# A change to a kernel

A Trainium2 kernel in raw Bass. Each change is traced through the code before it is run; then its result is given, and at the end why.

## The inputs

The reference program's inputs, by name, type and shape:

~~~text
L0_attn_x: float32 [1, 1024, 256]
L0_attn_w_qkv: float32 [256, 768]
L0_attn_w_g: float32 [256, 256]
L0_attn_w_proj: float32 [256, 256]
L0_attn_gn_weight: float32 [256]
L0_attn_gn_bias: float32 [256]
L0_ffn_gate_w: float32 [256, 768]
L0_ffn_up_w: float32 [256, 768]
L0_ffn_down_w: float32 [768, 256]
L0_ffn_gate_scale: float32 [768]
L0_ffn_up_scale: float32 [768]
L0_ffn_down_scale: float32 [256]
~~~

## The kernel

This version passes the check below. Parts that the changes do not touch are left out, as marked.

~~~python
from contextlib import ExitStack
import numpy as np
import concourse.bass as bass
from concourse import mybir
F32, F32R, F16, U32 = mybir.dt.float32, mybir.dt.float32r, mybir.dt.float16, mybir.dt.uint32
ALU = mybir.AluOpType
ACT = mybir.ActivationFunctionType
AX = mybir.AxisListType
P = 128
T, C, I = 1024, 256, 768
H, D = 16, 16
NT = T // P
KC = C // P
NI = I // P
TH = 4
GT = TH * P
NG = NT // TH
HG = 4
EPS = 1e-5
EXP_BITS, HALF_BIT = 0x7F800000, 0x00400000
LIFT = 2.0 ** 20
GRID_MIN = 1.5 * 2.0 ** -6 * LIFT
W_SCALE = 1.125 * 2.0 ** 119
H_SCALE = 2.0 ** -90
F_SCALE = 2.0 ** -60
GRID_SLOTS = 4
CUTS = [0, 128, 384, 512, 768]
PIECES = [(m, a, b) for a, b in zip(CUTS, CUTS[1:]) for m in ("gate", "up")] + [("down", 0, 3), ("down", 3, 6)]
PRODUCTS = ([(g, i) for g in range(NG) for i in range(3)] + [(g, 3) for g in range(NG)]
            + [(g, i) for g in range(NG) for i in range(4, NI)]
            + [(g, i) for g in range(NG, 2 * NG) for i in range(NI)])
PIECES_NEEDED = [2, 4, 4, 6, 8, 8]
REST_ON_POOL = [0, 1, 2, 6, 8, 11]
FUSE_SLOTS = 4
SG_SLOTS = 4
WARM_UP = 5
def rests(n):
    on_pool = sum(j < n for j in REST_ON_POOL)
    return n - on_pool, on_pool
# ... lines 40 to 47 left out
    scale = dim_scale[None, :] ** (pos[:, None] / f(512.0))
# ... lines 49 to 63 left out
def macaron(nc, x, w_qkv, w_g, w_proj, gn_w, gn_b, gate_w, up_w, down_w, gate_s, up_s, down_s,
            rotation_t, mask_t, out):
    with ExitStack() as ctx:
        def sb(name, shape, dt=F32):
            return ctx.enter_context(nc.sbuf_tensor(name, shape, dt))
        def sem(name):
            return ctx.enter_context(nc.semaphore(name))
# ... lines 71 to 73 left out
        grid = sb("grid", [P, GRID_SLOTS, KC * 384])
# ... lines 75 to 119 left out
        raws = {m: raw[:, i * KC * I:(i + 1) * KC * I] for i, m in enumerate(("gate", "up", "down"))}
# ... lines 121 to 125 left out
        v_own = [v2[:, b].rearrange("p (a e) w -> p a (e w)", e=2).rearrange("p a (u w) -> p a u w", w=D)[:, :, 0::3]
                 for b in range(2)]
        def piece(base, q):
            m, a, b = PIECES[q]
            if m == "down":
                return base[:, a * C:b * C].rearrange("p (k n) -> p k n", k=b - a)
            return base.rearrange("p (k n) -> p k n", k=KC)[:, :, a:b]
        def packed(ring, q):
            m, a, b = PIECES[q]
            k, n = (b - a, C) if m == "down" else (KC, b - a)
            return ring[:, q % GRID_SLOTS, 0:k * n].rearrange("p (k n) -> p k n", k=k)
        bank = [ctx.enter_context(nc.psum_tensor(f"bank{i}", [P, 512], F32)) for i in range(8)]
# ... lines 138 to 144 left out
        b_gn = [bank[7]] * (NT - 2) + [bank[6], bank[0]]
        x_in = [sem(f"x_in{n}") for n in range(3)]
        mask_in, rows_in, ds_in = sem("mask_in"), sem("rows_in"), sem("ds_in")
        raw_in = [sem(f"raw_in{q}") for q in range(len(PIECES))]
        wqkv_in, wg_in, wp_in, early_in, late_in, stored = (
            sem(n) for n in ("wqkv_in", "wg_in", "wp_in", "early_in", "late_in", "stored"))
        lifted, exp_done, added, sub_done, w_ready = (
            sem(n) for n in ("lifted", "exp_done", "added", "sub_done", "w_ready"))
        shift_done, h_act = sem("shift_done"), sem("h_act")
        vec_turned, vec_done, ds_done, const_done, v_zero = (
            sem(n) for n in ("vec_turned", "vec_done", "ds_done", "const_done", "v_zero"))
        stats_done, aggr_done, ve_done, rstd_done, h_done, turned = (
            sem(n) for n in ("stats_done", "aggr_done", "ve_done", "rstd_done", "h_done", "turned"))
        hhi_done, hlo_done, gate_done, up_done, silu_done, fuse_done, fhi_done, flo_dve = (
# ... lines 159 to 179 left out
        def _(sp):
            x_dram = x.rearrange("b (g t p) c -> (b g) p t c", g=NG, p=P)
            out_dram = out.rearrange("b (t p) c -> (b t) p c", p=P)
            w_dram = {"gate": gate_w.rearrange("(k p) n -> p k n", p=P), "up": up_w.rearrange("(k p) n -> p k n", p=P),
                      "down": down_w.rearrange("(k p) n -> p k n", p=P)}
            def load_piece(q):
                m, a, b = PIECES[q]
                src = w_dram[m][:, a:b, :] if m == "down" else w_dram[m][:, :, a:b]
                sp.dma_start(piece(raws[m], q), src).then_inc(raw_in[q], 16)
            load_piece(0)
            sp.dma_start(xt[:, 0:2, :], x_dram[0][:, 0:2, :]).then_inc(x_in[0], 16)
            sp.dma_start(xt[:, 2:TH, :], x_dram[0][:, 2:TH, :]).then_inc(x_in[1], 16)
            load_piece(1)
            load_piece(2)
            load_piece(3)
            sp.dma_start(msk[:, :], mask_t).then_inc(mask_in, 16)
            for src, at, n in ((gate_s, 0, NI), (up_s, NI, NI), (gn_w, 2 * NI, KC), (gn_b, 2 * NI + KC, KC)):
                sp.dma_start(rows[at:at + n, :], src.rearrange("(i p) -> i p", p=P)).then_inc(rows_in, 16)
            sp.dma_start(xt[:, TH:NT, :], x_dram[1]).then_inc(x_in[2], 16)
            for q in range(4, len(PIECES)):
                load_piece(q)
            sp.dma_start(ds[:, :], down_s.partition_broadcast(P)).then_inc(ds_in, 16)
            sp.dma_start(wqkv[:, :, :], w_qkv.rearrange("(k p) n -> p k n", p=P)).then_inc(wqkv_in, 16)
            sp.dma_start(wg[:, :, :], w_g.rearrange("(k p) n -> p k n", p=P)).then_inc(wg_in, 16)
            sp.dma_start(wp[:, :, :], w_proj.rearrange("(k p) n -> p k n", p=P)).then_inc(wp_in, 16)
            table = rotation_t.rearrange("(t p) c -> p t c", p=P)
            sp.wait_ge(sub_done, len(PIECES) - 2)
            sp.dma_start(rotation[:, 0:early, :], table[:, 0:early, :]).then_inc(early_in, 16)
            sp.wait_ge(sub_done, len(PIECES))
            sp.dma_start(rotation[:, early:NT, :], table[:, early:NT, :]).then_inc(late_in, 16)
            for t in range(NT):
                sp.wait_ge(out_done, t + 1)
                sp.dma_start(out_dram[t], xt[:, t, :]).then_inc(stored, 16)
            sp.wait_ge(stored, 16 * NT)
        @block.gpsimd
        def _(pool):
            def roots(i):
                a, b = root_groups[i]
                pool.wait_ge(aggr_done, b)
                pool.tensor_scalar(ve[:, a:b], mv[:, a:b, 1], EPS, None, ALU.add).then_inc(ve_done, 1)
                pool.wait_ge(ve_done, i + 1)
                pool.tensor_tensor(rstd[:, a:b], ve[:, a:b], neg_half[:, 0:b - a], ALU.pow).then_inc(rstd_done, 1)
            def rest_f(j):
                pool.wait_ge(fhi_done, j + 1)
                g, i = PRODUCTS[j]
                pool.tensor_tensor(flo[:, g % NG, i, :], fuse[:, j % FUSE_SLOTS, :], fhi[:, g % NG, i, :].bitcast(F32),
                                   ALU.subtract).then_inc(flo_pool, 1)
            def add_down(t):
                pool.wait_ge(yd_done, t + 1)
                pool.tensor_tensor(x1[:, t, :], yd[:, t % 2, :], xt[:, t, :], ALU.add).then_inc(x1_done, 1)
            def group_roots(c):
                pool.wait_ge(gvar_done, c + 1)
                if c >= 1:
                    pool.wait_ge(grstd_done, c)
                pool.tensor_scalar(gve[:, :], gvar[:, :], 1.0 / D, EPS, ALU.mult, ALU.add).then_inc(gve_done, 1)
                pool.wait_ge(gve_done, c + 1)
                if c >= 2:
                    pool.wait_ge(gn_done, c - 1)
                pool.tensor_tensor(grstd[:, c % 2], gve[:, :], neg_half[:, :], ALU.pow).then_inc(grstd_done, 1)
            def add_state(c):
                pool.wait_ge(kvm_done, c + 1)
                if c >= 2:
                    pool.wait_ge(state_done, c - 1)
                    pool.wait_ge(gn_done, c - 1)
                pool.wait_ge(y_half, KC * c)
                pool.tensor_tensor(state[:, (c + 1) % 2], state[:, c % 2], kvm[:, :, :], ALU.add).then_inc(state_done, 1)
            pool.memset(neg_half[:, :], -0.5).then_inc(const_done, 1)
            pool.memset(v2[:, :, :, :], 0.0).then_inc(v_zero, 1)
            pool.wait_ge(const_done, 1)
            roots(0)
            roots(1)
            for n in range(0, 3):
                rest_f(n)
            rest_f(6)
            rest_f(8)
            add_down(0)
            add_down(1)
            roots(2)
            rest_f(11)
            add_down(2)
# ... lines 260 to 276 left out
            group_roots(NT - 2)
            group_roots(NT - 1)
            roots(NG + NT + 2)
            roots(NG + NT + 3)
        @block.scalar
        def _(act):
            def lift(q):
                act.wait_ge(raw_in[q], 16)
                if q >= GRID_SLOTS:
                    act.wait_ge(w_ready, q - GRID_SLOTS + 1)
                nc.scalar.activation(packed(grid, q), piece(raws[PIECES[q][0]], q), ACT.Copy,
                                     scale=LIFT).then_inc(lifted, 1)
            def to_weights(q):
                act.wait_ge(sub_done, q + 1)
                nc.scalar.activation(piece(wr[PIECES[q][0]][:, :], q), packed(grid, q), ACT.Copy,
                                     scale=-W_SCALE).then_inc(w_ready, 1)
            def norm_act(n):
                act.wait_ge(shift_done, n // TH + 1)
                if n >= TH:
                    act.wait_ge(turned, n - TH + 1)
                nc.scalar.activation(h[:, n % TH, :], xt[:, n, :], ACT.Identity, scale=rstd[:, n:n + 1],
                                     bias=shift[:, n:n + 1]).then_inc(h_act, 1)
            def split_h(g, k):
                act.wait_ge(turned, (g if g < NG else g + NG) * TH + TH)
                if g >= NG:
                    act.wait_ge(up_done, NG * NI)
                nc.scalar.activation(hhi[:, k, g % NG, :], turn[g][k][:, :], ACT.Copy, scale=H_SCALE).then_inc(hhi_done, 1)
            def silu(j):
                if j == 0:
                    act.wait_ge(vec_done, 3)
                act.wait_ge(gate_done, j + 1)
                if j >= 2:
                    act.wait_ge(fuse_done, j - 1)
                i = PRODUCTS[j][1]
                nc.scalar.activation(gact[:, j % 2, :], pairs[j // (NG * NI)][j % 2][0][:, :], ACT.Silu,
                                     scale=gate_col[:, i:i + 1]).then_inc(silu_done, 1)
            def split_f(j):
                act.wait_ge(fuse_done, j + 1)
                if j >= NG * NI:
                    act.wait_ge(down_done, NT)
                g, i = PRODUCTS[j]
                nc.scalar.activation(fhi[:, g % NG, i, :], fuse[:, j % FUSE_SLOTS, :], ACT.Copy).then_inc(fhi_done, 1)
            def copy_h2(c):
                act.wait_ge(turned, NT + c + 1)
# ... lines 321 to 323 left out
                nc.scalar.activation(h2[:, c % 2, :, :], b_turn[:, 0:C].rearrange("p (k t) -> p k t", k=KC),
                                     ACT.Copy).then_inc(h2_done, 1)
            def copy_v(c):
                act.wait_ge(vg_done, c + 1)
# ... lines 328 to 332 left out
                nc.scalar.activation(v_own[c % 2], b_vg[:, 0:C].rearrange("p (a e w) -> p a e w", e=2, w=D),
                                     ACT.Copy).then_inc(v_done, 1)
                if c >= SG_SLOTS:
                    act.wait_ge(go_done, c - SG_SLOTS + 1)
                nc.scalar.activation(sg[:, c % SG_SLOTS, :, :], b_vg[:, C:2 * C].rearrange("p (k t) -> p k t", k=KC),
                                     ACT.Silu).then_inc(sg_done, 1)
            def copy_qk(c):
# ... lines 340 to 347 left out
                if c >= 1:
                    act.wait_ge(y_half, KC * c)
                nc.scalar.activation(qT[:, :, :], q_src, ACT.Copy).then_inc(qT_copied, 1)
            def copy_y(c):
                act.wait_ge(y_half, KC * (c + 1))
                if c >= 2:
                    act.wait_ge(y_turned, c - 1)
                nc.scalar.activation(yT[:, c % 2, :, :], b_y.rearrange("p (k t) -> p k t", k=KC),
                                     ACT.Copy).then_inc(yT_done, 1)
            def square(c):
                act.wait_ge(gd_done, c + 1)
# ... lines 359 to 365 left out
                for k in range(KC):
                    last = nc.scalar.activation(ga[:, k, :], b_gn[c][:, C + k * P:C + (k + 1) * P], ACT.Identity,
                                                scale=gnw_col[:, k:k + 1], bias=gnb_col[:, k:k + 1])
                last.then_inc(ga_done, 1)
            act.wait_ge(const_done, 1)
            nc.scalar.activation(warm[:, :], neg_half[:, 0:1], ACT.Silu)
            lift(0)
            to_weights(0)
            lift(1)
            lift(2)
            norm_act(0)
            norm_act(2)
            to_weights(1)
            lift(3)
            split_h(0, 0)
            split_h(0, 1)
            to_weights(2)
            lift(4)
            to_weights(3)
            silu(0)
            lift(5)
            lift(6)
            norm_act(4)
            norm_act(6)
            silu(1)
            lift(7)
            split_h(1, 0)
            split_h(1, 1)
            to_weights(4)
            silu(2)
            split_f(0)
            split_f(1)
            to_weights(5)
            silu(3)
            lift(8)
            split_f(2)
            silu(4)
            to_weights(6)
            split_f(3)
            silu(5)
            lift(9)
            to_weights(7)
            split_f(4)
            silu(6)
            split_f(5)
            silu(7)
            split_f(6)
            to_weights(8)
            silu(8)
            split_f(7)
            split_f(8)
            silu(9)
            to_weights(9)
            silu(10)
            split_f(9)
            split_f(10)
            silu(11)
            split_f(11)
            copy_h2(0)
# ... lines 425 to 463 left out
                if j > j0 + NI:
                    split_f(j - 1)
            split_f(j0 + 2 * NI - 1)
        @block.vector
        def _(dve):
            def grid_step(q):
                dve.wait_ge(lifted, q + 1)
                dve.tensor_scalar(packed(grid, q).bitcast(U32), packed(grid, q).bitcast(U32),
                                  EXP_BITS, HALF_BIT, ALU.bitwise_and, ALU.bitwise_or).then_inc(exp_done, 1)
            def grid_add(q):
                dve.wait_ge(exp_done, q + 1)
                w = piece(raws[PIECES[q][0]], q)
                dve.scalar_tensor_tensor(out=w, in0=packed(grid, q), scalar=GRID_MIN, in1=w,
                                         op0=ALU.max, op1=ALU.add).then_inc(added, 1)
            def grid_sub(q):
                dve.wait_ge(added, q + 1)
                dve.scalar_tensor_tensor(out=packed(grid, q), in0=packed(grid, q), scalar=GRID_MIN,
                                         in1=piece(raws[PIECES[q][0]], q),
                                         op0=ALU.max, op1=ALU.subtract).then_inc(sub_done, 1)
            def shift_rows(g):
                a, b = root_groups[g]
                dve.wait_ge(rstd_done, g + 1)
                dve.scalar_tensor_tensor(out=shift[:, a:b], in0=mv[:, a:b, 0], scalar=-1.0, in1=rstd[:, a:b],
                                         op0=ALU.mult, op1=ALU.mult).then_inc(shift_done, 1)
            def tile_stats(n):
                if n < NT:
                    dve.wait_ge(x_in[min(n // 2, 2)], 16)
                elif n < 2 * NT:
                    dve.wait_ge(x1_done, n - NT + 1)
                else:
                    dve.wait_ge(x2_done, n - 2 * NT + 1)
                src = xt if n < NT else x1
                dve.bn_stats(stats[:, n, :], src[:, n % NT, :]).then_inc(stats_done, 1)
            def mean_var(n):
                dve.wait_ge(stats_done, n + 1)
                dve.bn_aggr(mv[:, n, :], stats[:, n, :]).then_inc(aggr_done, 1)
            def norm_stats(a, b):
                for n in range(a, b):
                    tile_stats(n)
                for n in range(a, b):
                    mean_var(n)
            def turned_vectors():
                dve.wait_ge(vec_turned, 1)
                dve.tensor_scalar(vec[:, 0:NI], bank[7][:, 0:NI], 1.0 / (W_SCALE * H_SCALE), None,
                                  ALU.mult).then_inc(vec_done, 1)
                dve.tensor_scalar(vec[:, NI:2 * NI], bank[7][:, NI:2 * NI], F_SCALE / (W_SCALE * H_SCALE), None,
                                  ALU.mult).then_inc(vec_done, 1)
                dve.tensor_copy(vec[:, 2 * NI:], bank[7][:, 2 * NI:2 * NI + 2 * KC]).then_inc(vec_done, 1)
            def half_scale():
                dve.wait_ge(ds_in, 16)
                dve.tensor_scalar(ds[:, :], ds[:, :], 0.5 / (W_SCALE * F_SCALE), None, ALU.mult).then_inc(ds_done, 1)
            def norm_tile(n):
                dve.wait_ge(rstd_done, roots_until(n))
                if n >= TH:
                    dve.wait_ge(turned, n - TH + 1)
                src = xt if n < NT else x1
                dve.tensor_scalar(h[:, n % TH, :], src[:, n % NT, :], mv[:, n, 0:1], rstd[:, n:n + 1],
                                  ALU.subtract, ALU.mult).then_inc(h_done, 1)
            def norm(a, b):
                for n in range(a, b):
                    norm_tile(n)
            def rest_h(g, k):
                dve.wait_ge(hhi_done, KC * g + k + 1)
                if g >= NG:
                    dve.wait_ge(up_done, NG * NI)
                dve.scalar_tensor_tensor(out=hlo[:, k, g % NG, :], in0=turn[g][k][:, :], scalar=H_SCALE,
                                         in1=hhi[:, k, g % NG, :].bitcast(F32), op0=ALU.mult,
                                         op1=ALU.subtract).then_inc(hlo_done, 1)
            def fuse_up(j):
                dve.wait_ge(up_done, j + 1)
                dve.wait_ge(silu_done, j + 1)
                if j == 0:
                    dve.wait_ge(vec_done, 3)
                last = j - FUSE_SLOTS
                if last >= 0:
                    if last in REST_ON_POOL:
                        dve.wait_ge(flo_pool, rests(last + 1)[1])
                    else:
                        dve.wait_ge(flo_dve, rests(last + 1)[0])
                i = PRODUCTS[j][1]
                dve.scalar_tensor_tensor(out=fuse[:, j % FUSE_SLOTS, :], in0=pairs[j // (NG * NI)][j % 2][1][:, :], scalar=up_col[:, i:i + 1],
                                         in1=gact[:, j % 2, :], op0=ALU.mult, op1=ALU.mult).then_inc(fuse_done, 1)
            def rest_f(j):
                dve.wait_ge(fhi_done, j + 1)
                if j >= NG * NI:
                    dve.wait_ge(down_done, NT)
                g, i = PRODUCTS[j]
                dve.tensor_tensor(flo[:, g % NG, i, :], fuse[:, j % FUSE_SLOTS, :], fhi[:, g % NG, i, :].bitcast(F32),
                                  ALU.subtract).then_inc(flo_dve, 1)
            def scale_down(d):
                dve.wait_ge(down_done, d + 1)
                if d == 0:
                    dve.wait_ge(ds_done, 1)
                if 2 <= d < NT + 2:
                    dve.wait_ge(x1_done, min(d - 1, NT))
                dve.tensor_tensor(yd[:, d % 2, :], downs[d][:, 0:C], ds[:, :], ALU.mult).then_inc(yd_done, 1)
            def add_down(d):
                dve.wait_ge(yd_done, d + 1)
                dve.tensor_tensor(xt[:, d - NT, :], yd[:, d % 2, :], x1[:, d - NT, :], ALU.add).then_inc(out_done, 1)
# ... lines 563 to 574 left out
            def rotate(c):
# ... lines 576 to 583 left out
                dve.tensor_tensor(ro[:, :, 1], rc2[:, :, 1], rs2[:, :, 0], ALU.add).then_inc(rot_done, 1)
            def mask_scores(c, r):
                dve.wait_ge(sc_done, c + 1)
                if c >= 1:
                    dve.wait_ge(y_half, KC * c)
                dve.tensor_tensor(sc[:, r].rearrange("p k m t -> p (k m) t"),
                                  b_sc[r][:, :].rearrange("p (g t) -> p g t", t=P),
                                  causal.unsqueeze(1).to_broadcast([P, 2 * KC, P]), ALU.mult).then_inc(sc_masked, 1)
            def mask_kv(c):
                dve.wait_ge(kv_done, c + 1)
                if c >= 2:
                    dve.wait_ge(state_done, c - 1)
                dst = kvm[:, :, :] if c else state[:, 1]
                dve.tensor_tensor(dst, b_kv.rearrange("p (k d) -> p k d", k=KC),
                                  own.unsqueeze(1).to_broadcast([P, KC, P]), ALU.mult).then_inc(kvm_done, 1)
            def per_head(t):
                return t.rearrange("p (h d) -> p h d", h=H)
            def group_mean(c):
                dve.wait_ge(y_turned, c + 1)
                if c >= 1:
                    dve.wait_ge(gd_done, c)
                dve.tensor_reduce(gsum[:, :], per_head(b_turned_y[c][:, 0:C]), AX.X, ALU.add).then_inc(gsum_done, 1)
                dve.wait_ge(gsum_done, c + 1)
                if c >= 2:
                    dve.wait_ge(gn_done, c - 1)
                dve.scalar_tensor_tensor(out=per_head(gd[:, c % 2]), in0=gsum[:, :].unsqueeze(2).to_broadcast([P, H, D]),
                                         scalar=-1.0 / D, in1=per_head(b_turned_y[c][:, 0:C]),
                                         op0=ALU.mult, op1=ALU.add).then_inc(gd_done, 1)
            def group_var(c):
                dve.wait_ge(gsq_done, c + 1)
                if c >= 1:
                    dve.wait_ge(gve_done, c)
                dve.tensor_reduce(gvar[:, :], per_head(gsq[:, :]), AX.X, ALU.add).then_inc(gvar_done, 1)
            def group_norm(c):
                dve.wait_ge(grstd_done, c + 1)
                if c >= 1:
                    dve.wait_ge(gn_turned, c)
                dve.tensor_tensor(per_head(gn[:, :]), per_head(gd[:, c % 2]),
                                  grstd[:, c % 2].unsqueeze(2).to_broadcast([P, H, D]), ALU.mult).then_inc(gn_done, 1)
            def gated(c):
                dve.wait_ge(ga_done, c + 1)
                dve.wait_ge(sg_done, c + 1)
                if c >= 1:
                    dve.wait_ge(proj_done, c)
                dve.tensor_tensor(go[:, :, :], ga[:, :, :], sg[:, c % SG_SLOTS, :, :], ALU.mult).then_inc(go_done, 1)
            def add_proj(c):
                dve.wait_ge(proj_done, c + 1)
                dve.tensor_tensor(x1[:, c, :], b_gn[c][:, C:2 * C], x1[:, c, :], ALU.add).then_inc(x2_done, 1)
            grid_step(0)
            grid_add(0)
            grid_sub(0)
            tile_stats(0)
            tile_stats(1)
            mean_var(0)
            tile_stats(2)
            mean_var(1)
            tile_stats(3)
            mean_var(2)
            mean_var(3)
            grid_step(1)
            grid_add(1)
            grid_sub(1)
            shift_rows(0)
            norm_tile(1)
            norm_tile(3)
            grid_step(2)
            grid_add(2)
            turned_vectors()
            rest_h(0, 0)
            rest_h(0, 1)
            grid_sub(2)
            grid_step(3)
            grid_add(3)
            grid_sub(3)
            for n in range(4, 8):
                tile_stats(n)
            for n in range(4, 8):
                mean_var(n)
            fuse_up(0)
            grid_step(4)
            grid_add(4)
            grid_sub(4)
            shift_rows(1)
            norm_tile(5)
            norm_tile(7)
            fuse_up(1)
            rest_h(1, 0)
            rest_h(1, 1)
            grid_step(5)
            grid_add(5)
            grid_sub(5)
            fuse_up(2)
            grid_step(6)
            grid_add(6)
            grid_sub(6)
            fuse_up(3)
            grid_step(7)
            grid_add(7)
            fuse_up(4)
            grid_sub(7)
            half_scale()
            fuse_up(5)
            grid_step(8)
            rest_f(3)
            fuse_up(6)
            grid_add(8)
            rest_f(4)
            fuse_up(7)
            grid_sub(8)
            rest_f(5)
            fuse_up(8)
            grid_step(9)
            grid_add(9)
            grid_sub(9)
            rest_f(7)
            fuse_up(9)
            fuse_up(10)
            rest_f(9)
            scale_down(0)
            rest_f(10)
# ... lines 704 to 718 left out
            scale_down(5)
            scale_down(6)
            norm_tile(NT + 2)
            scale_down(7)
            for c in range(NT - 1):
                if c >= 2:
                    group_mean(c - 2)
                    group_var(c - 2)
                rotate_parts(c + 1)
                mask_kv(c)
                mask_scores(c, 0)
                mask_scores(c, 1)
                if c >= 3:
                    add_proj(c - 3)
                if c == NT - 2:
                    norm_stats(2 * NT + TH - 1, 2 * NT + TH)
                if c >= 2:
                    group_norm(c - 2)
                mask_scores(c, 2)
                mask_scores(c, 3)
                if c == NT - 2:
                    norm(2 * NT, 2 * NT + TH - 1)
                rotate(c + 1)
                if c + 3 < NT:
                    norm_stats(NT + c + 3, NT + c + 4)
                elif c == NT - 3:
                    norm_stats(2 * NT, 2 * NT + TH - 1)
                else:
                    norm_tile(2 * NT + TH - 1)
                if c >= 2:
                    gated(c - 2)
                if c + 3 < NT:
                    norm(NT + c + 3, NT + c + 4)
            c, j0 = NT - 1, NG * NI
            group_mean(c - 2)
            group_var(c - 2)
            group_mean(c - 1)
            mask_scores(c, 0)
            mask_scores(c, 1)
            group_var(c - 1)
            add_proj(c - 3)
            mask_scores(c, 2)
            mask_scores(c, 3)
            rest_h(2, 0)
            group_norm(c - 2)
            rest_h(2, 1)
            group_mean(c)
            gated(c - 2)
            group_norm(c - 1)
            group_var(c)
            fuse_up(j0)
            gated(c - 1)
            add_proj(c - 2)
            rest_f(j0)
            fuse_up(j0 + 1)
            norm_stats(2 * NT + TH, 2 * NT + TH + 1)
            group_norm(c)
            add_proj(c - 1)
            norm_stats(2 * NT + TH + 1, 2 * NT + TH + 2)
            gated(c)
            rest_f(j0 + 1)
            fuse_up(j0 + 2)
            add_proj(c)
            norm_stats(3 * NT - 2, 3 * NT)
            norm(2 * NT + TH, 3 * NT - 2)
            fuse_up(j0 + 3)
            rest_f(j0 + 2)
            norm(3 * NT - 2, 3 * NT)
            rest_f(j0 + 3)
            fuse_up(j0 + 4)
            rest_f(j0 + 4)
            fuse_up(j0 + 5)
            rest_h(3, 0)
            rest_h(3, 1)
            rest_f(j0 + 5)
            for i in range(NI):
                fuse_up(j0 + NI + i)
                if i:
                    rest_f(j0 + NI + i - 1)
                if i in (0, 1):
# ... lines 799 to 807 left out
        def _(pe):
            def keep_busy(n):
                for _ in range(n):
                    pe.matmul(bank[6][:, 0:C], zeros[:, 0:P], zeros[:, 0:C], start=True, stop=True)
            def turn_h(g):
                n0 = (g if g < NG else g + NG) * TH
                if g == 1:
                    pe.wait_ge(hlo_done, KC)
                if g == 2:
                    pe.wait_ge(rs_done, NT)
                    pe.wait_ge(sg_done, NT)
                if g == 3:
                    pe.wait_ge(gd_done, NT)
                    pe.wait_ge(x2_done, NT - 1)
                for t in range(TH):
                    if g < NG and t % 2 == 0:
                        pe.wait_ge(h_act, g * TH // 2 + t // 2 + 1)
                    else:
                        pe.wait_ge(h_done, normed_until(n0 + t))
                    for k in range(KC):
                        mm = pe.transpose(turn[g][k][:, t * P:(t + 1) * P], h[:, (n0 + t) % TH, k * P:(k + 1) * P], ident)
                    mm.then_inc(turned, 1)
            def first_gate_up():
                pe.wait_ge(hhi_done, KC)
                for half in (hhi, hlo):
                    if half is hlo:
                        pe.wait_ge(hlo_done, KC)
                    for m in ("gate", "up"):
                        pe.wait_ge(w_ready, 1 if m == "gate" else PIECES_NEEDED[0])
                        for k in range(KC):
                            mm = pe.matmul(pairs[0][0][m == "up"][:, :], wr[m][:, k * I:k * I + P], half[:, k, 0, :],
# ... lines 839 to 841 left out
            def gate_up(j, parts=("gate", "up")):
                g, i = PRODUCTS[j]
                if g < NG:
                    pe.wait_ge(w_ready, PIECES_NEEDED[i])
                if i == 0:
                    pe.wait_ge(hhi_done, KC * (g + 1))
                if j >= 2:
                    pe.wait_ge(silu_done, j - 1)
                    pe.wait_ge(fuse_done, j - 1)
                if j == NG * NI:
                    pe.wait_ge(hlo_done, KC * (NG + 1))
                elif j == NG * NI + 1:
                    pe.wait_ge(sc_masked, HG * NT)
                for m in parts:
                    dst = pairs[g // NG][j % 2][m == "up"]
                    for half in (hhi, hlo):
                        if half is hlo:
                            pe.wait_ge(hlo_done, KC * (g + 1))
                        for k in range(KC):
                            mm = pe.matmul(dst[:, :], wr[m][:, k * I + i * P:k * I + (i + 1) * P], half[:, k, g % NG, :],
                                           start=(k == 0 and half is hhi), stop=(k == KC - 1 and half is hlo))
                    mm.then_inc(gate_done if m == "gate" else up_done, 1)
            def down(d, first=0, last=NI):
                g, t = divmod(d, TH)
                n = products_until(g, last - 1)
                pe.wait_ge(flo_dve, rests(n)[0])
                pe.wait_ge(flo_pool, rests(n)[1])
                if d == 0:
                    pe.wait_ge(w_ready, len(PIECES) - 1 if last <= NI // 2 else len(PIECES))
                if first == 0:
                    if d == 1:
                        pe.wait_ge(vec_done, 3)
                    elif 2 <= d < NT or NT + 2 <= d < NT + 6:
                        pe.wait_ge(yd_done, d - 1)
                    elif d == NT:
                        pe.wait_ge(gd_done, NT - 1)
                        pe.wait_ge(x2_done, NT - 2)
                    elif d == NT + 1:
                        pe.wait_ge(x2_done, NT)
                    elif d >= NT + 6:
                        pe.wait_ge(hlo_done, 2 * NG * KC)
                for i in range(first, last):
                    for half in (fhi, flo):
                        mm = pe.matmul(downs[d][:, 0:C], half[:, g % NG, i, t * P:(t + 1) * P],
                                       wr["down"][:, i * C:(i + 1) * C],
                                       start=(i == 0 and half is fhi), stop=(i == NI - 1 and half is flo))
                if last == NI:
                    mm.then_inc(down_done, 1)
# ... lines 890 to 924 left out
            def turn_qk(c):
                pe.wait_ge(rot_done, 2 * (c + 1))
                if c == 0:
                    pe.wait_ge(fuse_done, NG * NI)
                else:
                    pe.wait_ge(sc_masked, HG * (c - 1) + 1)
                for a in range(2 * KC):
                    mm = pe.transpose(b_qkT[:, a * P:(a + 1) * P], rot[:, c % 2, a * P:(a + 1) * P], ident)
                mm.then_inc(qk_turned, 1)
# ... lines 934 to 948 left out
            def values(c, k):
                if k == 0:
                    pe.wait_ge(v_done, c + 1)
                    if c < NT - 1:
                        pe.wait_ge(kvm_done, c + 1)
                    if c >= 1:
                        pe.wait_ge(yT_done, c)
                        pe.wait_ge(qT_copied, c + 1)
                    if c >= 2:
                        pe.wait_ge(state_done, c - 1)
                if c >= 1:
                    pe.matmul(b_y[:, k * P:(k + 1) * P], state[:, c % 2, k, :], qT[:, k, :], start=True, stop=False,
                              skip_group_check=True)
                for r in range(HG):
                    pe.wait_ge(sc_masked, c * HG + r + 1)
                    for m in range(2):
                        hd = (k * HG + r) * 2 + m
                        mm = pe.matmul(b_y[r * 2 * D:(r + 1) * 2 * D, k * P:(k + 1) * P], v2[:, c % 2, hd, :],
                                       sc[:, r, k, m, :], start=(c == 0 and m == 0), stop=(m == 1), skip_group_check=True)
                mm.then_inc(y_half, 1)
# ... lines 969 to 980 left out
            def turn_y(c):
# ... lines 982 to 984 left out
                elif c == NT - 1:
                    pe.wait_ge(sc_masked, HG * NT)
                elif c == NT - 2:
                    pe.wait_ge(gd_done, c)
# ... lines 989 to 997 left out
            def turn_gn(c):
                pe.wait_ge(gn_done, c + 1)
                if c == NT - 1:
                    pe.wait_ge(yT_done, NT)
                elif c == NT - 2:
                    pe.wait_ge(sc_masked, HG * NT)
                elif c >= 1:
                    pe.wait_ge(x2_done, c)
                pe.wait_ge(gd_done, NT - 1 if c >= NT - 3 else c + 1)
                for k in range(KC):
                    mm = pe.transpose(b_gn[c][:, C + k * P:C + (k + 1) * P], gn[:, k * P:(k + 1) * P], ident)
                mm.then_inc(gn_turned, 1)
            def project_out(c):
                pe.wait_ge(go_done, c + 1)
                if c == 0:
                    pe.wait_ge(wp_in, 16)
                pe.wait_ge(gd_done, NT - 1 if c >= NT - 4 else c + 2)
                pe.wait_ge(ga_done, c + 1)
                for k in range(KC):
# ... lines 1017 to 1022 left out
            pe.wait_ge(mask_in, 16)
            pe.wait_ge(rows_in, 16 * 4)
            pe.transpose(bank[7][:, 0:2 * NI + 2 * KC], rows[:, :], ident[0:2 * NI + 2 * KC, 0:2 * NI + 2 * KC]).then_inc(vec_turned, 1)
            turn_h(0)
            keep_busy(1)
            first_gate_up()
            keep_busy(4)
            gate_up(1)
            gate_up(2)
            keep_busy(1)
            turn_h(1)
            keep_busy(1)
            for j in range(3, 9):
                gate_up(j)
            down(0, 0, NI // 2)
            down(1, 0, NI // 2)
            gate_up(9)
            gate_up(10)
# ... lines 1041 to 1058 left out
            for c in range(NT - 1):
                scores(c)
                if c >= 3:
                    project_out(c - 3)
                project_vg(c + 1)
                if c + 2 < NT:
                    turn_h2(c + 2)
                if c >= 2:
                    turn_gn(c - 2)
                values(c, 0)
                values(c, 1)
                if c >= 1:
                    turn_y(c - 1)
                turn_qk(c + 1)
                if c + 2 < NT:
                    project_qk(c + 2)
                if c + 1 < NT - 1:
                    update_state(c + 1)
            c, j0 = NT - 1, NG * NI
            turn_h(2)
# ... lines 1079 to 1100 left out
            down(NT + 1)
            gate_up(j0 + NI + 1)
            down(NT + 2)
            down(NT + 3)
            for j in range(j0 + NI + 2, j0 + 2 * NI):
                gate_up(j)
            d = NT + TH
            down(d, 0, NI - 2)
            for d in range(NT + TH + 1, 2 * NT):
                down(d, 0, NI - 2)
                down(d - 1, NI - 2)
            down(2 * NT - 1, NI - 2)
_INS = ["L0_attn_x", "L0_attn_w_qkv", "L0_attn_w_g", "L0_attn_w_proj", "L0_attn_gn_weight", "L0_attn_gn_bias",
        "L0_ffn_gate_w", "L0_ffn_up_w", "L0_ffn_down_w", "L0_ffn_gate_scale", "L0_ffn_up_scale", "L0_ffn_down_scale"]
def kernel(**inputs):
    import concourse.bacc as bacc
    from concourse.bass_utils import run_bass_kernel_spmd
    nc = bacc.Bacc("TRN2", target_bir_lowering=False, num_devices=1)
# ... lines 1119 to 1121 left out
    for name, a in given.items():
        arrays[f"in_{name}"] = a
        args.append(nc.dram_tensor(f"in_{name}", a.shape, mybir.dt.from_np(a.dtype), kind="ExternalInput").ap())
    out = nc.dram_tensor("out", (1, T, C), F32, kind="ExternalOutput").ap()
# ... lines 1126 to 1129 left out
~~~

## The check

Each version is built for the chip and then run in the instruction-level simulator with its race detector on. The run must end, and the outputs must be finite and agree with the reference within bounds. A version can fail by a data race, a semaphore race, a deadlock, NaN or inf, wrong values, a read of memory that it has not written, or a refusal by the build. The simulator fills memory that was never written with NaN and refuses most reads of bytes that still belong to an earlier tile.

## Change 1, to the kernel above

~~~diff
--- before.py
+++ after.py
@@ -19,17 +19,20 @@
 EPS = 1e-5
 EXP_BITS, HALF_BIT = 0x7F800000, 0x00400000
 LIFT = 2.0 ** 20
-GRID_MIN = 1.5 * 2.0 ** -6 * LIFT
+GRID_MIN = 1.5 * 2.0 ** -6
 W_SCALE = 1.125 * 2.0 ** 119
 H_SCALE = 2.0 ** -90
 F_SCALE = 2.0 ** -60
-GRID_SLOTS = 4
-CUTS = [0, 128, 384, 512, 768]
+GRID_SLOTS = 3
+CUTS = [0, 128, 384, 768]
 PIECES = [(m, a, b) for a, b in zip(CUTS, CUTS[1:]) for m in ("gate", "up")] + [("down", 0, 3), ("down", 3, 6)]
-PRODUCTS = ([(g, i) for g in range(NG) for i in range(3)] + [(g, 3) for g in range(NG)]
-            + [(g, i) for g in range(NG) for i in range(4, NI)]
+SUB_ON_POOL = [0, 2, 4, 6]
+def subs(n):
+    on_pool = sum(q < n for q in SUB_ON_POOL)
+    return n - on_pool, on_pool
+PRODUCTS = ([(g, i) for g in range(NG) for i in range(3)] + [(g, i) for g in range(NG) for i in range(3, NI)]
             + [(g, i) for g in range(NG, 2 * NG) for i in range(NI)])
-PIECES_NEEDED = [2, 4, 4, 6, 8, 8]
+PIECES_NEEDED = [2, 4, 4, 6, 6, 6]
 REST_ON_POOL = [0, 1, 2, 6, 8, 11]
 FUSE_SLOTS = 4
 SG_SLOTS = 4
@@ -148,8 +151,8 @@
         raw_in = [sem(f"raw_in{q}") for q in range(len(PIECES))]
         wqkv_in, wg_in, wp_in, early_in, late_in, stored = (
             sem(n) for n in ("wqkv_in", "wg_in", "wp_in", "early_in", "late_in", "stored"))
-        lifted, exp_done, added, sub_done, w_ready = (
-            sem(n) for n in ("lifted", "exp_done", "added", "sub_done", "w_ready"))
+        exp_done, clip_done, added, sub_dve, sub_pool, w_ready = (
+            sem(n) for n in ("exp_done", "clip_done", "added", "sub_dve", "sub_pool", "w_ready"))
         shift_done, h_act = sem("shift_done"), sem("h_act")
         vec_turned, vec_done, ds_done, const_done, v_zero = (
             sem(n) for n in ("vec_turned", "vec_done", "ds_done", "const_done", "v_zero"))
@@ -190,11 +193,11 @@
             sp.dma_start(xt[:, 0:2, :], x_dram[0][:, 0:2, :]).then_inc(x_in[0], 16)
             sp.dma_start(xt[:, 2:TH, :], x_dram[0][:, 2:TH, :]).then_inc(x_in[1], 16)
             load_piece(1)
-            load_piece(2)
-            load_piece(3)
             sp.dma_start(msk[:, :], mask_t).then_inc(mask_in, 16)
             for src, at, n in ((gate_s, 0, NI), (up_s, NI, NI), (gn_w, 2 * NI, KC), (gn_b, 2 * NI + KC, KC)):
                 sp.dma_start(rows[at:at + n, :], src.rearrange("(i p) -> i p", p=P)).then_inc(rows_in, 16)
+            load_piece(2)
+            load_piece(3)
             sp.dma_start(xt[:, TH:NT, :], x_dram[1]).then_inc(x_in[2], 16)
             for q in range(4, len(PIECES)):
                 load_piece(q)
@@ -203,9 +206,11 @@
             sp.dma_start(wg[:, :, :], w_g.rearrange("(k p) n -> p k n", p=P)).then_inc(wg_in, 16)
             sp.dma_start(wp[:, :, :], w_proj.rearrange("(k p) n -> p k n", p=P)).then_inc(wp_in, 16)
             table = rotation_t.rearrange("(t p) c -> p t c", p=P)
-            sp.wait_ge(sub_done, len(PIECES) - 2)
+            sp.wait_ge(sub_dve, subs(len(PIECES) - 2)[0])
+            sp.wait_ge(sub_pool, subs(len(PIECES) - 2)[1])
             sp.dma_start(rotation[:, 0:early, :], table[:, 0:early, :]).then_inc(early_in, 16)
-            sp.wait_ge(sub_done, len(PIECES))
+            sp.wait_ge(sub_dve, subs(len(PIECES))[0])
+            sp.wait_ge(sub_pool, subs(len(PIECES))[1])
             sp.dma_start(rotation[:, early:NT, :], table[:, early:NT, :]).then_inc(late_in, 16)
             for t in range(NT):
                 sp.wait_ge(out_done, t + 1)
@@ -213,6 +218,10 @@
             sp.wait_ge(stored, 16 * NT)
         @block.gpsimd
         def _(pool):
+            def subtract(q):
+                pool.wait_ge(added, q + 1)
+                pool.tensor_tensor(packed(grid, q), piece(raws[PIECES[q][0]], q), packed(grid, q),
+                                   ALU.subtract).then_inc(sub_pool, 1)
             def roots(i):
                 a, b = root_groups[i]
                 pool.wait_ge(aggr_done, b)
@@ -246,10 +255,14 @@
             pool.memset(neg_half[:, :], -0.5).then_inc(const_done, 1)
             pool.memset(v2[:, :, :, :], 0.0).then_inc(v_zero, 1)
             pool.wait_ge(const_done, 1)
+            subtract(0)
             roots(0)
+            subtract(2)
             roots(1)
+            subtract(4)
             for n in range(0, 3):
                 rest_f(n)
+            subtract(6)
             rest_f(6)
             rest_f(8)
             add_down(0)
@@ -280,16 +293,13 @@
             roots(NG + NT + 3)
         @block.scalar
         def _(act):
-            def lift(q):
-                act.wait_ge(raw_in[q], 16)
-                if q >= GRID_SLOTS:
-                    act.wait_ge(w_ready, q - GRID_SLOTS + 1)
-                nc.scalar.activation(packed(grid, q), piece(raws[PIECES[q][0]], q), ACT.Copy,
-                                     scale=LIFT).then_inc(lifted, 1)
             def to_weights(q):
-                act.wait_ge(sub_done, q + 1)
+                if q in SUB_ON_POOL:
+                    act.wait_ge(sub_pool, subs(q + 1)[1])
+                else:
+                    act.wait_ge(sub_dve, subs(q + 1)[0])
                 nc.scalar.activation(piece(wr[PIECES[q][0]][:, :], q), packed(grid, q), ACT.Copy,
-                                     scale=-W_SCALE).then_inc(w_ready, 1)
+                                     scale=W_SCALE).then_inc(w_ready, 1)
             def norm_act(n):
                 act.wait_ge(shift_done, n // TH + 1)
                 if n >= TH:
@@ -369,53 +379,40 @@
                 last.then_inc(ga_done, 1)
             act.wait_ge(const_done, 1)
             nc.scalar.activation(warm[:, :], neg_half[:, 0:1], ACT.Silu)
-            lift(0)
             to_weights(0)
-            lift(1)
-            lift(2)
+            to_weights(1)
             norm_act(0)
             norm_act(2)
-            to_weights(1)
-            lift(3)
             split_h(0, 0)
             split_h(0, 1)
             to_weights(2)
-            lift(4)
+            silu(0)
             to_weights(3)
-            silu(0)
-            lift(5)
-            lift(6)
+            silu(1)
             norm_act(4)
             norm_act(6)
-            silu(1)
-            lift(7)
             split_h(1, 0)
             split_h(1, 1)
+            split_f(0)
+            silu(2)
+            split_f(1)
             to_weights(4)
-            silu(2)
-            split_f(0)
-            split_f(1)
-            to_weights(5)
             silu(3)
-            lift(8)
             split_f(2)
             silu(4)
-            to_weights(6)
+            to_weights(5)
+            silu(5)
             split_f(3)
-            silu(5)
-            lift(9)
-            to_weights(7)
             split_f(4)
             silu(6)
             split_f(5)
+            to_weights(6)
             silu(7)
-            split_f(6)
-            to_weights(8)
             silu(8)
-            split_f(7)
-            split_f(8)
+            for n in range(6, 9):
+                split_f(n)
             silu(9)
-            to_weights(9)
+            to_weights(7)
             silu(10)
             split_f(9)
             split_f(10)
@@ -467,19 +464,22 @@
         @block.vector
         def _(dve):
             def grid_step(q):
-                dve.wait_ge(lifted, q + 1)
-                dve.tensor_scalar(packed(grid, q).bitcast(U32), packed(grid, q).bitcast(U32),
+                dve.wait_ge(raw_in[q], 16)
+                if q >= GRID_SLOTS:
+                    dve.wait_ge(w_ready, q - GRID_SLOTS + 1)
+                dve.tensor_scalar(packed(grid, q).bitcast(U32), piece(raws[PIECES[q][0]], q).bitcast(U32),
                                   EXP_BITS, HALF_BIT, ALU.bitwise_and, ALU.bitwise_or).then_inc(exp_done, 1)
+            def grid_clip(q):
+                dve.wait_ge(exp_done, q + 1)
+                dve.tensor_scalar(packed(grid, q), packed(grid, q), GRID_MIN, LIFT, ALU.max, ALU.mult).then_inc(clip_done, 1)
             def grid_add(q):
-                dve.wait_ge(exp_done, q + 1)
+                dve.wait_ge(clip_done, q + 1)
                 w = piece(raws[PIECES[q][0]], q)
-                dve.scalar_tensor_tensor(out=w, in0=packed(grid, q), scalar=GRID_MIN, in1=w,
-                                         op0=ALU.max, op1=ALU.add).then_inc(added, 1)
-            def grid_sub(q):
+                dve.tensor_tensor(w, w, packed(grid, q), ALU.add).then_inc(added, 1)
+            def subtract(q):
                 dve.wait_ge(added, q + 1)
-                dve.scalar_tensor_tensor(out=packed(grid, q), in0=packed(grid, q), scalar=GRID_MIN,
-                                         in1=piece(raws[PIECES[q][0]], q),
-                                         op0=ALU.max, op1=ALU.subtract).then_inc(sub_done, 1)
+                dve.tensor_tensor(packed(grid, q), piece(raws[PIECES[q][0]], q), packed(grid, q),
+                                  ALU.subtract).then_inc(sub_dve, 1)
             def shift_rows(g):
                 a, b = root_groups[g]
                 dve.wait_ge(rstd_done, g + 1)
@@ -630,8 +630,8 @@
                 dve.wait_ge(proj_done, c + 1)
                 dve.tensor_tensor(x1[:, c, :], b_gn[c][:, C:2 * C], x1[:, c, :], ALU.add).then_inc(x2_done, 1)
             grid_step(0)
+            grid_clip(0)
             grid_add(0)
-            grid_sub(0)
             tile_stats(0)
             tile_stats(1)
             mean_var(0)
@@ -641,60 +641,60 @@
             mean_var(2)
             mean_var(3)
             grid_step(1)
+            grid_clip(1)
             grid_add(1)
-            grid_sub(1)
+            subtract(1)
+            grid_step(2)
             shift_rows(0)
             norm_tile(1)
             norm_tile(3)
-            grid_step(2)
+            grid_clip(2)
             grid_add(2)
             turned_vectors()
             rest_h(0, 0)
             rest_h(0, 1)
-            grid_sub(2)
             grid_step(3)
+            grid_clip(3)
             grid_add(3)
-            grid_sub(3)
-            for n in range(4, 8):
+            subtract(3)
+            for n in range(4, 7):
                 tile_stats(n)
-            for n in range(4, 8):
+            mean_var(4)
+            fuse_up(0)
+            tile_stats(7)
+            for n in range(5, 8):
                 mean_var(n)
-            fuse_up(0)
             grid_step(4)
-            grid_add(4)
-            grid_sub(4)
+            grid_clip(4)
+            fuse_up(1)
             shift_rows(1)
             norm_tile(5)
             norm_tile(7)
-            fuse_up(1)
+            grid_add(4)
             rest_h(1, 0)
             rest_h(1, 1)
+            fuse_up(2)
             grid_step(5)
+            grid_clip(5)
+            fuse_up(3)
             grid_add(5)
-            grid_sub(5)
-            fuse_up(2)
+            fuse_up(4)
+            subtract(5)
             grid_step(6)
-            grid_add(6)
-            grid_sub(6)
-            fuse_up(3)
-            grid_step(7)
-            grid_add(7)
-            fuse_up(4)
-            grid_sub(7)
             half_scale()
             fuse_up(5)
-            grid_step(8)
+            grid_clip(6)
+            grid_add(6)
             rest_f(3)
             fuse_up(6)
-            grid_add(8)
+            grid_step(7)
             rest_f(4)
+            grid_clip(7)
             fuse_up(7)
-            grid_sub(8)
             rest_f(5)
+            grid_add(7)
             fuse_up(8)
-            grid_step(9)
-            grid_add(9)
-            grid_sub(9)
+            subtract(7)
             rest_f(7)
             fuse_up(9)
             fuse_up(10)
@@ -722,22 +722,17 @@
             scale_down(7)
             for c in range(NT - 1):
                 if c >= 2:
-                    group_mean(c - 2)
                     group_var(c - 2)
                 rotate_parts(c + 1)
                 mask_kv(c)
-                mask_scores(c, 0)
-                mask_scores(c, 1)
+                for r in range(HG):
+                    mask_scores(c, r)
                 if c >= 3:
                     add_proj(c - 3)
+                if c >= 2:
+                    group_norm(c - 2)
                 if c == NT - 2:
                     norm_stats(2 * NT + TH - 1, 2 * NT + TH)
-                if c >= 2:
-                    group_norm(c - 2)
-                mask_scores(c, 2)
-                mask_scores(c, 3)
-                if c == NT - 2:
-                    norm(2 * NT, 2 * NT + TH - 1)
                 rotate(c + 1)
                 if c + 3 < NT:
                     norm_stats(NT + c + 3, NT + c + 4)
@@ -747,18 +742,19 @@
                     norm_tile(2 * NT + TH - 1)
                 if c >= 2:
                     gated(c - 2)
+                if c >= 1:
+                    group_mean(c - 1)
                 if c + 3 < NT:
-                    norm(NT + c + 3, NT + c + 4)
+                    norm_tile(NT + c + 3)
+                elif c == NT - 3:
+                    norm(2 * NT, 2 * NT + TH - 1)
             c, j0 = NT - 1, NG * NI
-            group_mean(c - 2)
+            group_mean(c - 1)
             group_var(c - 2)
-            group_mean(c - 1)
-            mask_scores(c, 0)
-            mask_scores(c, 1)
+            for r in range(HG):
+                mask_scores(c, r)
             group_var(c - 1)
             add_proj(c - 3)
-            mask_scores(c, 2)
-            mask_scores(c, 3)
             rest_h(2, 0)
             group_norm(c - 2)
             rest_h(2, 1)
@@ -771,10 +767,9 @@
             add_proj(c - 2)
             rest_f(j0)
             fuse_up(j0 + 1)
-            norm_stats(2 * NT + TH, 2 * NT + TH + 1)
             group_norm(c)
             add_proj(c - 1)
-            norm_stats(2 * NT + TH + 1, 2 * NT + TH + 2)
+            norm_stats(2 * NT + TH, 2 * NT + TH + 2)
             gated(c)
             rest_f(j0 + 1)
             fuse_up(j0 + 2)
@@ -786,10 +781,10 @@
             norm(3 * NT - 2, 3 * NT)
             rest_f(j0 + 3)
             fuse_up(j0 + 4)
+            rest_h(3, 0)
+            rest_h(3, 1)
             rest_f(j0 + 4)
             fuse_up(j0 + 5)
-            rest_h(3, 0)
-            rest_h(3, 1)
             rest_f(j0 + 5)
             for i in range(NI):
                 fuse_up(j0 + NI + i)
@@ -1026,12 +1021,11 @@
             turn_h(0)
             keep_busy(1)
             first_gate_up()
-            keep_busy(4)
+            keep_busy(3)
             gate_up(1)
             gate_up(2)
-            keep_busy(1)
             turn_h(1)
-            keep_busy(1)
+            keep_busy(2)
             for j in range(3, 9):
                 gate_up(j)
             down(0, 0, NI // 2)
@@ -1063,13 +1057,13 @@
                 project_vg(c + 1)
                 if c + 2 < NT:
                     turn_h2(c + 2)
+                values(c, 0)
                 if c >= 2:
                     turn_gn(c - 2)
-                values(c, 0)
                 values(c, 1)
+                turn_qk(c + 1)
                 if c >= 1:
                     turn_y(c - 1)
-                turn_qk(c + 1)
                 if c + 2 < NT:
                     project_qk(c + 2)
                 if c + 1 < NT - 1:
@@ -1104,12 +1098,11 @@
             down(NT + 3)
             for j in range(j0 + NI + 2, j0 + 2 * NI):
                 gate_up(j)
-            d = NT + TH
-            down(d, 0, NI - 2)
-            for d in range(NT + TH + 1, 2 * NT):
+            for d in range(NT + TH, 2 * NT - 1):
                 down(d, 0, NI - 2)
-                down(d - 1, NI - 2)
-            down(2 * NT - 1, NI - 2)
+            for d in range(NT + TH, 2 * NT - 1):
+                down(d, NI - 2)
+            down(2 * NT - 1)
 _INS = ["L0_attn_x", "L0_attn_w_qkv", "L0_attn_w_g", "L0_attn_w_proj", "L0_attn_gn_weight", "L0_attn_gn_bias",
         "L0_ffn_gate_w", "L0_ffn_up_w", "L0_ffn_down_w", "L0_ffn_gate_scale", "L0_ffn_up_scale", "L0_ffn_down_scale"]
 def kernel(**inputs):
~~~

### Trace

1. Hunks in order.
- Constants: `GRID_MIN` unlifted, `GRID_SLOTS` 4 to 3, three cuts, `SUB_ON_POOL`/`subs`, `PRODUCTS`, `PIECES_NEEDED`.
- Semaphores: `lifted` and `sub_done` go; `clip_done`, `sub_dve`, `sub_pool` come.
- SP: pieces 2 and 3 load after the rows; both rotation loads wait on two counts.
- Pool: `subtract(0,2,4,6)` interleaved with `roots` and `rest_f`.
- ACT: `lift` removed, `to_weights` scale sign, new queue order.
- DVE: `grid_step` reads raw; new `grid_clip`; `grid_add`, `subtract` as `tensor_tensor`; new start order.
- DVE attention: `group_mean` one iteration earlier, masks together, `norm(16..18)` at the end of iteration 5.
- DVE tail: `norm_stats`, `rest_h(3)` moved.
- PE: `keep_busy` counts, `turn_gn` after `values(c, 0)`, `turn_qk` before `turn_y`, the last `down` calls.

2. Do the pieces fit? They are gate/up 0:128, 128:384, 384:768 and two down pieces, eight in all. The largest are 2*384 = 768 and 3*256 = 768 elements, and a slot has `KC * 384` = 768. Exact fit. Product i=0 needs pieces 0,1 (2); i=1,2 need pieces 2,3 (4); i=3..5 need 4,5 (6). `PIECES_NEEDED` is [2,4,4,6,6,6]. `down` asks for 7 then 8. Agreed.

3. Are the values the same? Before: exponent of w*2^20 with the half bit, max with 1.5*2^14, added to w, then G-(w+G), times -W_SCALE. Now: 1.5*2^e, max 1.5*2^-6, times 2^20, w+G, then (w+G)-G, times +W_SCALE. LIFT is a power of two, so G is equal and both signs flip. A zero w gives the minimum, finite. The bitwise op has U32 input and output; the arithmetic ops are fp32. All operands are SBUF, legal for GpSimd also.

4. Who writes `grid` and raw before each read? `grid_step` waits `raw_in[q]` at 16, writes slot q%3 and increments `exp_done`; `grid_clip` waits it; `grid_add` waits `clip_done` before overwriting raw, so the step's raw read is finished. Either subtract waits `added >= q+1`. Reuse: q=3 waits `w_ready >= 1`, q=5 waits 3, q=7 waits 5, and `to_weights` runs in order on ACT. Closed by `dve.wait_ge(w_ready, q - GRID_SLOTS + 1)`.

5. Subtract counts: `subs(1)[1]`=1, `subs(3)[1]`=2, `subs(5)[1]`=3, `subs(7)[1]`=4; on DVE q=1,3,5,7 give 1,2,3,4. Each semaphore has one incrementing engine. SP waits (3,3) for the early table and (4,4) for the late, all gate/up and then all pieces, as the 8 and 10 meant earlier.

6. Can the start deadlock? DVE `grid_add(0)` frees Pool `subtract(0)`; `mean_var(3)` frees `roots(0)`; `shift_rows(0)` then passes; `grid_add(2)` frees `subtract(2)`. ACT runs weights 0 and 1, norms 0 and 2, and `split_h(0,*)`; PE has turned four tiles by then. `grid_step(3)` needs `w_ready` 1. `silu(0)` follows `to_weights(2)`, whose subtract needs neither.
`fuse_up(0)` therefore passes. `aggr_done` 8 frees `roots(1)`, needed by `shift_rows(1)`. `gate_up(1)` needs `w_ready` 4, and `to_weights(3)` precedes `silu(1)`; `subtract(3)` precedes `fuse_up(0)`. No cycle.

7. Middle trips: does `fuse_up(3)` depend on later DVE work? `silu(3)` follows `to_weights(4)`, which needs Pool `subtract(4)` and `added` 5; `grid_add(4)` is before `fuse_up(2)`. `fuse_up(4)` needs `flo_pool` 1; Pool does it after `subtract(4)`. `to_weights(5)` follows `silu(4)`, and `subtract(5)` comes right after `fuse_up(4)`; `fuse_up(5)` comes later. Passed.

8. Last trips: `gate_up(6)` is (0,3) and needs `w_ready` 6. `to_weights(6)` before `silu(7)` needs `added` 7; `grid_add(6)` is before `fuse_up(6)`, and Pool has only `rest_f(0..2)` ahead. PE half-downs need `w_ready` 7 and three remainders, all before `fuse_up(9)`. `fuse_up(8)` waits `flo_dve` 2, met by rests 3 and 4. `rest_f(7)` needs `fhi_done` 8; ACT `split_f(8)` needs `fuse_done` 9, already issued. `to_weights(7)` needs `sub_dve` 4, issued before `fuse_up(9)`. `fuse_up(10)` waits `flo_pool` 4, after `subtract(6)`.

9. Does swapping products break slots? `fhi`/`flo` are indexed by (g,i), each once in j=0..11. The last g=0 product becomes j=8; if `products_until` is derived from `PRODUCTS`, `down(0)` needs rests (4,5), met. Its definition is left out.

10. Attention: is `group_mean(c-1)` met? In DVE iteration c it waits `y_turned >= c`. PE `turn_y(c-1)` sits behind `turn_qk(c+1)`, needing `rot_done` 2(c+2), and `rotate(c+1)` is earlier on DVE. Its `gn_done` wait is c-2, while `group_norm(c-2)` has just given c-1. Calls run 0..5 in the loop, then 6, then 7: each once.

11. Bank 7: can the earlier mean read collide? The Trainium skill's PSUM page says even two reads by different engines on one bank and quadrant collide. ACT reads `b_gn` for `ga`; DVE `gated(c-2)` waits `ga_done` and precedes `group_mean(c-1)`. `turn_gn(c-2)` and `project_out(c-3)` wait `gd_done` c-1, the mean of c-2, so they cannot write under it. The waits of `turn_y` are partly left out.

12. `turn_gn` behind `values(c, 0)`: that needs `sc_masked` 4c+4, and all four masks precede `group_norm(c-2)`. Gate for `add_proj(c-3)`: `project_out(c-3)` is earlier on PE and wants `gd_done` c-1, given at the end of the previous DVE iteration.

13. `norm(16,19)` at the end of iteration 5: stats need `x2_done` 3, and `add_proj(2)` is earlier. `turned` 13..15 come from `turn_h2(4..6)`, PE iterations 2..4. It also needs the Pool root group; the Pool loop is left out, so only a possible hazard.

14. Tail: `norm_stats(20,22)` needs `x2_done` 6; `add_proj(6)` gives 7. `rest_h(3,*)` now precedes `fuse_up(j0+5)`; it needs ACT's `split_h(3,*)`, whose place among the silus and splits is left out. The printed waits of `turn_h(3)` (`gd_done` 8, `x2_done` 7, norms through 23) are met earlier.

15. Last downs: 12, 13 and 14 are open together, then 15 whole. The `yd_done d-1` waits of 12 and 13 imply a bank pair; 14 and 15 wait `hlo_done` instead, implying others. `divmod` and completions stay in order 12,13,14,15. Filler matmuls only touch bank 6, which an unguarded filler already touched after `turn_h(1)`; its count is not an ordering, and its operands are unchanged.

16. Weighing: no printed line yields a fault. The riskiest new access is Pool's in-place `subtract` on a three-slot ring, closed by `pool.wait_ge(added, q + 1)` with the `w_ready` wait. The remaining risk is a deadlock through the unprinted ACT and Pool orders around `norm(16,19)` and `rest_h(3,*)`. The forecast is a pass.

Verdict before the run: it passes the check (chance of passing: 80 in 100).

### Result

The version passed the check.

## Why change 1 passed

A near version deadlocked:

~~~text
DeadlockException: Deadlock detected!
simulate(): machine quiescent with 18 timeline(s) still parked — deadlock:
  core 0 I-121: parked on SemWait { wait: SyncWait { sync_type: semaphore, id: 122, ant_name: Some("added"), wait_mode: sem_ge_imm, wait_value: Some(7), wait_reg: None }, receive_overhead_ns: 35 }
  core 0 I-1538: parked on SemWait { wait: SyncWait { sync_type: semaphore, id: 125, ant_name: Some("w_ready"), wait_mode: sem_ge_imm, wait_value: Some(6), wait_reg: None }, receive_overhead_ns: 12 }
[cut]
~~~

From that version to this one:

~~~diff
--- before.py
+++ after.py
@@ -400,6 +400,6 @@
             silu(3)
             split_f(2)
+            silu(4)
             to_weights(5)
-            silu(4)
             silu(5)
             split_f(3)
~~~

The easiest place to break is the scalar queue around the fused products. In this version `subtract(5)` runs on the vector queue after `fuse_up(4)`. `to_weights(5)` waits `sub_dve >= subs(6)[0]`, which is 3 (pieces 1, 3, 5). `fuse_up(4)` in turn waits `silu_done >= 5`. The order `silu(4)` then `to_weights(5)` lets the vector engine pass `fuse_up(4)` and issue `subtract(5)`.

The near version put `to_weights(5)` first. It then waited for `subtract(5)`, which was behind `fuse_up(4)`, which waited for `silu(4)`, which was behind `to_weights(5)`. The cycle follows from the code, because each queue reaches its waits in order. The printed message shows two consequences and not the pair itself. `w_ready >= 6` is likely `gate_up(6)`, product (0, 3) with `PIECES_NEEDED[3]` = 6, whose sixth increment is `to_weights(5)`. `added >= 7` is likely Pool's `subtract(6)`, because `grid_add(6)` stands after `fuse_up(5)` on the vector queue.

The ring reuse is held separately by `dve.wait_ge(w_ready, q - GRID_SLOTS + 1)`, and Pool's in-place subtract by `pool.wait_ge(added, q + 1)`.

The trace in hindsight. The forecast was right. Step 7 decided it: it states that `to_weights(5)` follows `silu(4)` and that `subtract(5)` comes right after `fuse_up(4)`, exactly the order that the near version lacked. The recounts of `subs`, `rests`, `w_ready` and the attention waits agree with the code. Steps that rested partly on left-out lines include 6 (the bounds of `root_groups`), 8 and 9 (`products_until`), 10 and 11 (the waits of `turn_y`), 13 (the Pool loop), 14 (ACT's place for `split_h(3,*)`) and 15 (the banks of `downs`). The pass settles the deadlock doubts of 13 and 14 in the simulator only; chip behaviour was not run.

To carry over. When a conversion chain is interleaved with a product pipeline on two in-order queues, check for each wait that its producer is not queued behind an instruction that needs work placed after that wait, here `to_weights(5)` against `silu(4)` and `fuse_up(4)`.
